# A change to a kernel

A Trainium2 kernel in raw Bass. Each change is traced through the code before it is run; then its result is given, and at the end why.

## The inputs

From the reference program:

~~~python
kernel_name = 'mk_seq_postln_d1_jaxref_r4_920df3'
_drawn_inputs = setup_inputs
def setup_inputs(seed: int=0):
    np.random.seed(seed)
    _w = jnp.asarray
    def _L0_attn_setup():
        import jax, jax.numpy as jnp
        import numpy as np
        B, T, C, H = (2, 512, 256, 16)
        HS = C // H
        def _rope_cos_sin(t, hs):
            pos = jnp.arange(t, dtype=jnp.float32)[:, None]
            i = jnp.arange(1, hs // 2 + 1, dtype=jnp.float32)[None]
            theta = 1.0 / 10000.0 ** (2.0 * (i - 1.0) / hs)
            ang = pos * theta
            return (jnp.cos(ang), jnp.sin(ang))
        def _apply_rope(u, cos, sin):
            u2 = u.reshape(*u.shape[:-1], HS // 2, 2)
            x0, x1 = (u2[..., 0], u2[..., 1])
            c = cos[None, None]
            s = sin[None, None]
            r0 = x0 * c - x1 * s
            r1 = x0 * s + x1 * c
            return jnp.stack([r0, r1], axis=-1).reshape(u.shape)
        key = jax.random.key(seed)
        ks = jax.random.split(key, 5)
        return {'x': jax.random.normal(ks[0], (B, T, C), dtype=jnp.float32), 'W_qkv': jax.random.normal(ks[1], (C, 3 * C), dtype=jnp.float32) * 0.02, 'b_qkv': jax.random.normal(ks[2], (3 * C,), dtype=jnp.float32) * 0.02, 'W_proj': jax.random.normal(ks[3], (C, C), dtype=jnp.float32) * 0.02, 'b_proj': jax.random.normal(ks[4], (C,), dtype=jnp.float32) * 0.02}
    _L0_attn_in = _L0_attn_setup()
    def _L0_ffn_setup():
        import jax, jax.numpy as jnp
        import numpy as np
        B, S, D = (4, 512, 256)
        E = 8
        DFF = 1024
        CAP_FACTOR = 1.25
        key = jax.random.key(seed)
        ks = jax.random.split(key, 4)
        std_gate = float(np.sqrt(0.1 / D))
        inputs = jax.random.normal(ks[0], (B, S, D), dtype=jnp.float32)
        gate_w = jax.random.normal(ks[1], (E, D), dtype=jnp.float32) * std_gate
        w1 = jax.random.normal(ks[2], (E, D, DFF), dtype=jnp.float32) * (1.0 / np.sqrt(D))
        b1 = jnp.zeros((E, DFF), dtype=jnp.float32)
        w2 = jax.random.normal(ks[3], (E, DFF, D), dtype=jnp.float32) * (1.0 / np.sqrt(DFF))
        b2 = jnp.zeros((E, D), dtype=jnp.float32)
        return {'inputs': inputs, 'gate_w': gate_w, 'w1': w1, 'b1': b1, 'w2': w2, 'b2': b2}
    _L0_ffn_in = _L0_ffn_setup()
    _d = {'L0_attn_x': _L0_attn_in['x'], 'L0_attn_W_qkv': _L0_attn_in['W_qkv'], 'L0_attn_b_qkv': _L0_attn_in['b_qkv'], 'L0_attn_W_proj': _L0_attn_in['W_proj'], 'L0_attn_b_proj': _L0_attn_in['b_proj'], 'L0_ffn_gate_w': _L0_ffn_in['gate_w'], 'L0_ffn_w1': _L0_ffn_in['w1'], 'L0_ffn_b1': _L0_ffn_in['b1'], 'L0_ffn_w2': _L0_ffn_in['w2'], 'L0_ffn_b2': _L0_ffn_in['b2']}
    _x0 = _d['L0_attn_x']
    _d['L0_attn_x'] = jax.random.normal(jax.random.fold_in(jax.random.key(seed), 1), (2, 2048, 256), dtype=_x0.dtype)
    del _x0
    return _d
def setup_inputs(seed=0):
    import zlib
    import numpy as np
    out = dict(_drawn_inputs(seed))
    spreads = {'L0_ffn_b1': (0.0, 0.569), 'L0_ffn_b2': (0.0, 0.406)}
    factors = {'L0_attn_W_qkv': 6.14, 'L0_attn_b_qkv': 4.281, 'L0_attn_W_proj': 3.342}
    for name, (base, spread) in spreads.items():
        noise = np.random.default_rng([zlib.crc32(name.encode()), seed]).standard_normal(out[name].shape)
        drawn = base * np.exp(spread * noise) if base else spread * noise
        out[name] = jnp.asarray(drawn.astype(out[name].dtype))
    for name, factor in factors.items():
        out[name] = (out[name] * factor).astype(out[name].dtype)
    return out
~~~

## The kernel

This version passes the check below. Parts that the changes do not touch are left out, as marked.

~~~python
import math
from contextlib import ExitStack
import numpy as np
import concourse.bass as bass
from concourse import mybir
F32 = mybir.dt.float32
BF16 = mybir.dt.bfloat16
F32R = mybir.dt.float32r
U32 = mybir.dt.uint32
ALU = mybir.AluOpType
ACT = mybir.ActivationFunctionType
AX = mybir.AxisListType
P = 128
B, T, C, H = 2, 2048, 256, 16
HS = C // H
KT = C // P
E, DFF = 8, 1024
CAP = math.ceil(1.25 * B * T / E)
CHUNK = 512
NCH = T // CHUNK
TPC = CHUNK // P
QKG = 2 * C // P
SCALE = 1.0 / math.sqrt(HS)
EPS = 1e-5
TERMS = [(0, 0), (0, 1), (1, 0), (1, 1), (0, 2), (2, 0)]
NTERM = len(TERMS)
SROWS = NTERM * HS
NPIECE = 3
KROWS = SROWS + NPIECE
HPU = 4
NG = H // HPU
UNITS = B * NG
VW = HS + 1
OW = P // HPU
LOWEST = -3.0e38
def in_register(engine, value):
    return value if isinstance(value, int) else engine.to_reg(value)
ORDER = range(NCH - 1, -1, -1)
STEPS = [(c, kb, max(0, kb * P - c * CHUNK)) for c in ORDER for kb in range(TPC * (c + 1))]
NSTEP = len(STEPS)
LAST = [max(n for n, s in enumerate(STEPS) if s[0] == c) for c in range(NCH)]
DIAG = [n for n, (c, kb, _) in enumerate(STEPS) if kb >= TPC * c]
NQT = T // P
NPROB = 4
LAG = 2
# ... lines 46 to 57 left out
        before = ORDER[at - 1]
# ... lines 59 to 63 left out
ITEMS, FOLD_AFTER, TURN_AT = max_items()
NRING = len(ITEMS)
NMAXROW = HPU * TPC
assert NRING % 3 == 0
LEAD = TURN_AT[NCH - 1] + 10
# ... lines 69 to 77 left out
            done += cost[m % NRING]
            m += 1
        plan.append((start, m))
    assert m == LEAD + NRING
    return plan
PLAN = max_plan()
def project_and_attend(nc, x, wqk, wv, bqk, rope_cos, rope_sin, ident, store_d, load_d, causal, o_d, no_rows,
                       slots_d):
    with ExitStack() as ctx:
        def sb(name, shape, dt=F32, own=ctx):
            return own.enter_context(nc.sbuf_tensor(name, shape, dt))
        def ps(name, shape, dt=F32, own=ctx):
            return own.enter_context(nc.psum_tensor(name, shape, dt))
        def sem(name):
            return ctx.enter_context(nc.semaphore(name))
        id_s = sb("p1_id", [P, P])
# ... lines 94 to 97 left out
        part_max = sb("part_max", [P, NQT, HPU, NCH])
        row_max = [sb(f"row_max{c}", [P, NMAXROW]) for c in range(NCH)]
        max_neg = [sb(f"max_neg{c}", [NMAXROW, P]) for c in range(NCH)]
        max_rest = sb("max_rest", [NMAXROW, P])
        max_rows = [[sb(f"max_rows{c}_{piece}", [NMAXROW, P], BF16) for piece in range(NPIECE)] for c in range(NCH)]
        bqk_s = sb("bqk_s", [P, QKG])
        rest_s = [sb(f"rest_s{i}", [P, QKG, CHUNK]) for i in range(2)]
        hi1 = sb("hi1", [P, QKG, CHUNK], BF16)
        mid = [sb(f"mid{i}", [P, QKG, CHUNK], BF16) for i in range(2)]
        low = [sb(f"low{i}", [P, QKG, CHUNK], BF16) for i in range(2)]
        with ExitStack() as early:
            wqk_s = sb("wqk_s", [P, KT, 2 * C], own=early)
            wv_s = sb("wv_s", [P, KT, C], own=early)
            cos_s = sb("cos_s", [P, T], own=early)
            sin_s = sb("sin_s", [P, T], own=early)
            xT = [sb(f"xT{i}", [P, KT, CHUNK], own=early) for i in range(2)]
            xin = [sb(f"xin{i}", [P, TPC, C], own=early) for i in range(2)]
            prod = [sb(f"prod{i}", [P, 4, CHUNK], own=early) for i in range(2)]
            roped_s = [sb(f"roped_s{i}", [P, QKG, CHUNK], own=early) for i in range(2)]
            hi = [sb("hi0", [P, QKG, CHUNK], BF16, own=early), hi1]
            psP = ps("psP", [P, QKG, CHUNK], own=early)
            psT = ps("psT", [P, KT, CHUNK], own=early)
            psV = ps("psV", [P, TPC, C], own=early)
        scratch = sb("scratch", [P, HPU, CHUNK])
        q_stack.append(sb("q_stack1", [P, NCH, HPU, CHUNK], BF16))
        k_stack.append(sb("k_stack1", [P, NCH, HPU, CHUNK], BF16))
        probs = [sb(f"probs{i}", [P, HPU, CHUNK]) for i in range(NPROB)]
        o_s = [sb(f"o_s{i}", [P, CHUNK]) for i in range(2)]
        scores = [ps(f"scores{p}", [P, 2, CHUNK]) for p in range(2)]
        ring = [ps(f"ring{i}", [P, CHUNK]) for i in range(3)]
        out_p = ps("out_p", [P, CHUNK])
        id_loaded = sem("id_loaded")
        mask_loaded = sem("mask_loaded")
        first_loaded = sem("first_unit_loaded")
        v_ones_set = sem("v_ones_set")
# ... lines 133 to 145 left out
        low_ready = sem("low_ready")
        v_ready = sem("v_ready")
        pieces_stored = [sem(f"pieces_stored{i}") for i in range(2)]
        CHUNKS = B * NCH
        PIECE_DMAS = 16 * NPIECE * QKG
# ... lines 151 to 159 left out
        o_stored = [sem(f"o_stored{i}") for i in range(2)]
# ... lines 161 to 166 left out
        N_LOAD = 2 * NTERM
        MAX_DMAS = 16 * NPIECE
        MAX_PRIMED = [1 + MAX_DMAS] + [1] * (NCH - 1)
        N_CUT = NPIECE + 1
        block = ctx.enter_context(nc.Block())
        @block.sync
        def _(sp):
            def load_x(n):
                if n >= 2:
                    sp.wait_ge(x_turned, n - 1)
                sp.dma_start(xin[n % 2][:], x[n // NCH, n % NCH]).then_inc(x_loaded[n % 2], 16)
            def store_piece(n, piece, g):
                k, ready, tile = ((0, hi_ready, hi), (1, mid_ready, mid), (2, low_ready, low))[piece]
                cols = slice(n % NCH * CHUNK, (n % NCH + 1) * CHUNK)
                sp.wait_ge(ready, QKG * n + g + 1)
                sp.dma_start(store_d[n // NCH, k, g // 2, g % 2, :, :, cols],
                             tile[n % 2][:, g, :]).then_inc(pieces_stored[n % 2], 16)
            def load_first_unit(row_groups):
                for r in row_groups:
                    rows = slice(r * HS, (r + 1) * HS)
                    for stack, side, piece in ((q_stack, 0, TERMS[r][0]), (k_stack, 1, TERMS[r][1])):
                        sp.dma_start(stack[0][rows], load_d[0, piece, side, 0].rearrange(
                            "d j (c t) -> d c j t", t=CHUNK)).then_inc(first_loaded, 16)
            for semaphore in (o_copied, *o_stored, pair_read):
                sp.sem_inc(semaphore, 1)
            sp.sem_inc(pv_done, NPROB)
            for c in range(NCH):
                sp.sem_inc(max_loaded[c], MAX_PRIMED[c])
            sp.dma_start(id_s[:], ident).then_inc(id_loaded, 16)
            load_x(0)
            sp.dma_start(wqk_s[:], wqk).then_inc(wqk_loaded, 16)
            sp.dma_start(bqk_s[:], bqk).then_inc(wqk_loaded, 16)
            for part, cols in enumerate((slice(0, CHUNK), slice(CHUNK, T))):
                sp.dma_start(cos_s[:, cols], rope_cos[:, cols]).then_inc(rope_loaded[part], 16)
                sp.dma_start(sin_s[:, cols], rope_sin[:, cols]).then_inc(rope_loaded[part], 16)
                if part == 0:
                    sp.dma_start(wv_s[:], wv).then_inc(wv_loaded, 16)
                    load_x(1)
            sp.dma_start(mask_s[:], causal).then_inc(mask_loaded, 16)
            for n in range(CHUNKS):
                if n + 2 < CHUNKS:
                    load_x(n + 2)
                for piece, side in ((0, 0), (0, 1), (1, 0), (2, 0)):
                    for g in (2 * side, 2 * side + 1):
                        store_piece(n, piece, g)
                for piece in (1, 2):
                    for g in (2, 3):
                        store_piece(n, piece, g)
                if n == NCH:
                    for i in range(2):
                        sp.wait_ge(pieces_stored[i], PIECE_DMAS * NCH // 2)
                    load_first_unit(range(0, NTERM // 2))
                if n == NCH + 1:
                    load_first_unit(range(NTERM // 2, NTERM))
            def load_chunk(b, g, i, c):
                cols = slice(c * CHUNK, (c + 1) * CHUNK)
                for r, (qp, kp) in enumerate(TERMS):
                    rows = slice(r * HS, (r + 1) * HS)
                    for stack, side, piece in ((q_stack, 0, qp), (k_stack, 1, kp)):
                        sp.dma_start(stack[i][rows, c],
                                     load_d[b, piece, side, g, :, :, cols]).then_inc(stack_loaded[i][c], 16)
            def load_max(c, i, uses):
                sp.wait_ge(max_cut[c], N_CUT * uses)
                for pc in range(NPIECE):
                    sp.dma_start(q_stack[i][SROWS + pc:SROWS + pc + 1, c], max_rows[c][pc][:]).then_inc(max_loaded[c], 16)
            def store_o(u, b, g, c):
                copied = in_register(sp, 1 + NCH * u + NCH - c)
                sp.wait_ge(o_copied, copied)
                sp.dma_start(o_d[NCH * b + c, g], o_s[c % 2][:]).then_inc(o_stored[c % 2], 16)
            def unit(u, b, g, i, last, two_ahead):
                for c in (2, 1):
                    load_max(c, i, u + 1)
                store_o(u, b, g, 3)
                blocks = slice(u * E * NBLK // UNITS, (u + 1) * E * NBLK // UNITS)
                sp.dma_start(slots_d[:, blocks], no_rows[:, blocks]).then_inc(slots_filled, 16)
                if two_ahead:
                    load_chunk(two_ahead[0], two_ahead[1], i, 3)
                load_max(0, i, u + 2)
                store_o(u, b, g, 2)
                if two_ahead:
                    load_chunk(two_ahead[0], two_ahead[1], i, 2)
                if not last:
                    load_max(3, 1 - i, u + 2)
                for c in (1, 0):
                    store_o(u, b, g, c)
                    if two_ahead:
                        load_chunk(two_ahead[0], two_ahead[1], i, c)
            load_max(3, 0, 1)
            sp.wait_ge(x_turned, CHUNKS)
            sp.wait_ge(v_projected, 2 * CHUNKS)
            sp.wait_ge(multiplied, 8 * CHUNKS)
            sp.wait_ge(roped, QKG * CHUNKS)
            for i in range(2):
                sp.wait_ge(pieces_stored[i], PIECE_DMAS * CHUNKS // 2)
            for c in ORDER:
                load_chunk(0, 1, 1, c)
            half = NG // 2
            for k in range(0, half):
                for i in range(2):
# ... lines 266 to 273 left out
            for i in range(2):
                sp.wait_ge(o_stored[i], 1 + 16 * UNITS * NCH // 2)
        @block.tensor
        def _(pe):
            def turn(n):
# ... lines 279 to 285 left out
                last.then_inc(x_turned, 1)
            def project_side(n, side):
                for g in (2 * side, 2 * side + 1):
                    if n:
                        pe.wait_ge(multiplied, 8 * (n - 1) + 4 * side + 2 * (g % 2 + 1))
                    for kt in range(KT):
                        last = nc.tensor.matmul(psP[:, g, :], wqk_s[:, kt, g * P:(g + 1) * P], xT[n % 2][:, kt, :],
# ... lines 293 to 315 left out
            def score_pair(u, i, n, p):
                c, kb, off = STEPS[n]
                if u == 0 and n == 0:
                    pe.wait_ge(multiplied, 8 * CHUNKS)
                pe.wait_ge(exp_done[p], NSTEP * u + n)
                for hh in range(2):
# ... lines 322 to 327 left out
            def pv_step(u, i, n):
# ... lines 329 to 334 left out
                if u == 0 and n == 0:
                    pe.wait_ge(v_ready, 2 * CHUNKS)
                    pe.wait_ge(out_cleared, 1)
                if kb == 0:
# ... lines 339 to 344 left out
            def max_item(u, i, m, uses):
# ... lines 346 to 351 left out
                if u == 0 and m == 2:
                    pe.wait_ge(v_ready, 2 * CHUNKS - 1)
                if u or m >= 3:
                    pe.wait_ge(ring_read, NRING * u + m - 2)
# ... lines 356 to 361 left out
            def turn_maxima(c, u, m):
                pe.wait_ge(folded[c], u + 1)
                pe.wait_ge(ring_read, NRING * u + m - 2)
                nc.tensor.transpose(ring[m % 3][0:NMAXROW, 0:P], row_max[c][:], id_s[:]).then_inc(ring_full, 1)
            def maxima(u, i, uses, first, stop):
                for m in range(first, stop):
# ... lines 368 to 394 left out
            def unit(u, i, uses, ahead):
                for n in range(LAG, NSTEP):
                    step(u, i, uses, n, ahead, (u, i, n - LAG))
                for n in range(NSTEP - LAG, NSTEP):
                    if ahead:
                        step(u + 1, 1 - i, uses[1:], n + LAG - NSTEP, ahead, (u, i, n))
                    else:
                        pv_step(u, i, n)
# ... lines 403 to 464 left out
            def unit(u, follows):
                for n in range(NSTEP):
                    exp_step(u, n)
                    if n == LAG - 1 and follows:
                        copy_o(u - 1, 0)
                    for c in ORDER:
                        if n - LAG == LAST[c]:
                            copy_o(u, c)
# ... lines 473 to 479 left out
        def _(dve):
# ... lines 481 to 520 left out
            rest(CHUNKS - 1, 1)
            dve.wait_ge(v_ready, 2 * CHUNKS)
            nc.vector.memset(out_p[:], 0.0).then_inc(out_cleared, 1)
            dve.wait_ge(folded[0], 1)
# ... lines 525 to 575 left out
        def _(pool):
            nc.gpsimd.memset(k_stack[0][SROWS:KROWS], 1.0).then_inc(ones_set, 1)
            pool.wait_ge(ones_set, 1)
            for n in range(CHUNKS):
                if n >= 2:
                    pool.wait_ge(pieces_stored[n % 2], PIECE_DMAS * (n // 2))
                for g in range(QKG):
                    pool.wait_ge(mid_ready, QKG * n + g + 1)
                    nc.gpsimd.tensor_tensor(low[n % 2][:, g, :], rest_s[n % 2][:, g, :], mid[n % 2][:, g, :],
                                            ALU.subtract).then_inc(low_ready, 1)
            pool.wait_ge(x_turned, CHUNKS)
            pool.wait_ge(v_projected, 2 * CHUNKS)
            pool.wait_ge(multiplied, 8 * CHUNKS)
            pool.wait_ge(roped, QKG * CHUNKS)
            pool.wait_ge(low_ready, QKG * CHUNKS)
            nc.gpsimd.memset(k_stack[1][SROWS:KROWS], 1.0).then_inc(ones_set, 1)
            pool.wait_ge(ones_set, 2)
            def cut_maxima(c, u, m):
                first, second, third = (rows[:] for rows in max_rows[c])
                pool.wait_ge(max_loaded[c], 1 + MAX_DMAS * u)
                pool.wait_ge(ring_read, NRING * u + m + 1)
                nc.gpsimd.tensor_copy(first, max_neg[c][:]).then_inc(max_cut[c], 1)
                pool.wait_ge(max_cut[c], N_CUT * u + 1)
                nc.gpsimd.tensor_tensor(max_rest[:], max_neg[c][:], first, ALU.subtract).then_inc(max_cut[c], 1)
                pool.wait_ge(max_cut[c], N_CUT * u + 2)
                nc.gpsimd.tensor_copy(second, max_rest[:]).then_inc(max_cut[c], 1)
                pool.wait_ge(max_cut[c], N_CUT * u + 3)
                nc.gpsimd.tensor_tensor(third, max_rest[:], second, ALU.subtract).then_inc(max_cut[c], 1)
            def mask(u, n):
                off = STEPS[n][2]
                for p in range(2):
                    pool.wait_ge(exp_done[p], NSTEP * u + n + 1)
                block_ = probs[n % NPROB][:, :, off:off + P]
                nc.gpsimd.affine_select(out=block_, in_=block_, compare_op=ALU.is_ge, fill=0.0, base=0,
                                        pattern=[[0, HPU], [1, P]], channel_multiplier=-1).then_inc(masked, 1)
            for m in range(LEAD):
                if isinstance(ITEMS[m], int):
                    cut_maxima(ITEMS[m], 0, m)
            for u in range(0, UNITS):
                for n, (first, stop) in enumerate(PLAN):
                    if n in DIAG:
                        mask(u, n)
                    for m in range(first, stop):
                        v, k = u + m // NRING, m % NRING
                        if isinstance(ITEMS[k], int) and (v < UNITS or k == TURN_AT[0]):
                            cut_maxima(ITEMS[k], v, k if v < UNITS else 0)
RW = C + 4
PROB, TOKEN = C, C + 1
NOWHERE = 1.0e6
TILES = B * T // P
NBLK = CAP // P
FT = DFF // P
assert CAP == NBLK * P
def project_and_gate(nc, x, o_d, wproj, bproj, bv, gate, ident, before, ones, prefer, slot_base, tok0, slots_d, out_d,
                     w_whole, w_first):
    with ExitStack() as ctx:
        def sb(name, shape, dt=F32):
            return ctx.enter_context(nc.sbuf_tensor(name, shape, dt))
        def ps(name, shape, dt=F32):
            return ctx.enter_context(nc.psum_tensor(name, shape, dt))
        def sem(name):
            return ctx.enter_context(nc.semaphore(name))
        wproj_s = sb("wproj_s", [P, KT, C])
        bproj_s = sb("bproj_s", [P, C])
        bv_s = sb("bv_s", [P, KT, P])
        bias_s = sb("bias_s", [P, C])
        gate_s = sb("gate_s", [P, KT, E])
        id_s = sb("p3_id", [P, P])
        before_s = sb("before_s", [P, P], BF16)
        ones_s = sb("ones_s", [P, P], BF16)
        prefer_s = sb("prefer_s", [P, TPC, E])
        slot_base_s = sb("slot_base_s", [P, TPC, E])
        token_s = sb("token_s", [P, TPC])
        eps_s = sb("eps_s", [P, 1])
        primer = sb("p3_primer", [2, P])
        count_s = sb("count_s", [P, E])
        o_s = [sb(f"p3_o{i}", [P, NG, CHUNK]) for i in range(2)]
        x_s = [sb(f"p3_x{i}", [P, TPC, C]) for i in range(2)]
        xb = [sb(f"xb{i}", [P, TPC, C]) for i in range(2)]
        rden = [sb(f"rden{i}", [P, H]) for i in range(2)]
        y_s = [sb(f"y_s{i}", [P, H, HS]) for i in range(2)]
        yT = [sb(f"yT{i}", [P, KT, P]) for i in range(2)]
        res = [sb(f"res{i}", [P, TPC, C]) for i in range(2)]
        stats = [sb(f"stats{i}", [P, 6]) for i in range(2)]
# ... lines 660 to 686 left out
        psC = [ps(f"psC{i}", [P, CHUNK]) for i in range(2)]
        psD = ps("psD", [P, KT, CHUNK])
        psL = ps("psL", [P, CHUNK])
        logits = psL[:, 0:TPC * E].rearrange("p (t e) -> p t e", e=E)
        ranks = psL[:, 64:64 + TPC * E].rearrange("p (t e) -> p t e", e=E)
        counts = psL[:, 128:128 + E]
        w_loaded = sem("w3_loaded")
        w_first_loaded = sem("w_first_loaded")
        set_up = sem("set_up")
        v_bias_projected = sem("v_bias_projected")
        bias_ready = sem("bias_ready")
        loaded = [sem(f"loaded{i}") for i in range(2)]
        o_turned = sem("o_turned")
        y_ready = sem("y_ready")
        y_turned = sem("y_turned")
        yT_ready = sem("yT_ready")
        projected = sem("projected")
        xb_ready = sem("xb_ready")
# ... lines 705 to 723 left out
        ranks_ready = sem("ranks_ready")
        slots_ready = sem("slots_ready")
        rows_sent = [sem(f"rows_sent{i}") for i in range(2)]
        NC3 = B * NCH
        n_w = 11
        N_GATE = 15
        primed = (plain_ready, *plain_stored, res_ready, slots_ready, yT_ready, y_ready)
        block = ctx.enter_context(nc.Block())
        @block.sync
        def _(sp):
            for semaphore in primed:
                sp.sem_inc(semaphore, 1)
            def load(n, i):
                sp.dma_start(o_s[i][:], o_d[n]).then_inc(loaded[i], 16)
                sp.dma_start(x_s[i][:], x[n]).then_inc(loaded[i], 16)
            def load_two_ahead(n, i):
                turned, summed = in_register(sp, TPC * (n + 1)), in_register(sp, n + 1)
                sp.wait_ge(w_loaded, 16 * (n_w - 1))
                sp.wait_ge(o_turned, turned)
                sp.wait_ge(xb_ready, summed)
                load(n + 2, i)
            def store(n, i):
                done = in_register(sp, 1 + TPC * (n + 1))
                sp.wait_ge(w_loaded, 16 * (n_w - 1))
                sp.wait_ge(plain_ready, done)
                sp.dma_start(out_d[n], plain[i][:]).then_inc(plain_stored[i], 16)
            load(0, 0)
            for dst, src in ((id_s, ident), (bproj_s, bproj), (wproj_s, wproj), (bv_s, bv), (gate_s, gate), (before_s, before),
                             (ones_s, ones), (prefer_s, prefer), (slot_base_s, slot_base), (token_s, tok0)):
                sp.dma_start(dst[:], src).then_inc(w_loaded, 16)
            load(1, 1)
            load_two_ahead(0, 0)
            for k in range(0, NC3 // 2 - 2):
                for i in (1, 0):
                    n = 2 * k + 2 - i
                    load_two_ahead(n, i)
                    store(n - 1, 1 - i)
            load_two_ahead(NC3 - 3, 1)
            for dst, src in zip(w_whole, w_first):
                sp.dma_start(dst[:], src).then_inc(w_first_loaded, 16)
            for n in range(NC3 - 4, NC3):
                store(n, n % 2)
            for i in range(2):
                sp.wait_ge(plain_stored[i], 1 + 16 * NC3 // 2)
            sp.wait_ge(w_first_loaded, 32)
        @block.tensor
        def _(pe):
            pe.wait_ge(w_loaded, 16 * (n_w - 1))
            for kt in range(KT):
                last = nc.tensor.matmul(psD[:, 0, 0:C], bv_s[:, kt, :], wproj_s[:, kt, :],
                                        start=(kt == 0), stop=(kt == KT - 1))
            last.then_inc(v_bias_projected, 1)
            def turn_o(n, i, h, t):
                if t == 0:
                    pe.wait_ge(loaded[i], 32 * (h + 1))
                if not (isinstance(n, int) and n == 0 and t < 2):
                    pe.wait_ge(y_ready, 1 + TPC * n + t - 1)
# ... lines 781 to 860 left out
            both(NC3 - 1, 1, NC3 // 2 - 1, None)
            turn_x1(NC3 - 1, 1)
            gate_logits(NC3 - 1)
            rank_chunk(NC3 - 1)
        @block.scalar
        def _(act):
            act.wait_ge(w_loaded, 16 * (n_w - 1))
            act.wait_ge(set_up, 2)
            def copy_yT(n, t):
                act.wait_ge(y_turned, TPC * n + t + 1)
                nc.scalar.activation(yT[t % 2][:], psB[:], ACT.Copy).then_inc(yT_ready, 1)
            def first_root(n, i):
                act.wait_ge(mv_ready, TPC * (n + 1))
# ... lines 874 to 909 left out
            second_root(NC3 - 1, 1)
            copy_x1T(NC3 - 1)
            plain_rows(NC3 - 1, 1, NC3 // 2 - 1, range(TPC))
            exponentials(NC3 - 1)
        @block.vector
        def _(dve):
            nc.vector.memset(eps_s[:], EPS).then_inc(set_up, 1)
            nc.vector.memset(count_s[:], 0.0).then_inc(set_up, 1)
            for i in range(2):
                nc.vector.memset(rows[i][:, :, C:RW], 0.0).then_inc(set_up, 1)
            dve.wait_ge(set_up, 4)
            dve.wait_ge(w_loaded, 16 * (n_w - 1))
            dve.wait_ge(v_bias_projected, 1)
            nc.vector.tensor_tensor(bias_s[:], psD[:, 0, 0:C], bproj_s[:], ALU.add).then_inc(bias_ready, 1)
            def normalise(n, t):
                m = TPC * n + t
# ... lines 926 to 1033 left out
            choose(NC3 - 1)
            place(NC3 - 1, 1)
        @block.gpsimd
        def _(pool):
            for i in range(2):
                nc.gpsimd.dma_start(primer[i:i + 1, :], ident[i:i + 1, :]).then_inc(rows_sent[i], 16)
            pool.wait_ge(w_loaded, 16 * (n_w - 1))
            pool.wait_ge(bias_ready, 1)
            def add_bias(n, i, h):
                pool.wait_ge(loaded[i], 32 * (h + 1))
                if not (isinstance(n, int) and n == 0):
                    pool.wait_ge(res_ready, 1 + TPC * (n - 1))
                nc.gpsimd.tensor_tensor(xb[i][:], x_s[i][:], bias_s[:].unsqueeze(1).to_broadcast([P, TPC, C]),
                                        ALU.add).then_inc(xb_ready, 1)
            def send(n, i):
                done = in_register(pool, 1 + (n + 1))
                pool.wait_ge(w_loaded, 16 * (n_w - 1))
                pool.wait_ge(slots_ready, done)
                for t in range(TPC):
                    nc.gpsimd.indirect_dma_start(
                        slots_d, bass.IndirectOffsetOnAxis(ap=slot[i][:, t:t + 1], axis=0),
                        rows[i][:, t, :], None, bounds_check=E * CAP - 1, oob_is_err=False,
                    ).then_inc(rows_sent[i], 16)
            add_bias(0, 0, 0)
            add_bias(1, 1, 0)
            for k in range(0, NC3 // 2 - 1):
                add_bias(2 * k + 2, 0, k + 1)
                send(2 * k, 0)
                add_bias(2 * k + 3, 1, k + 1)
                send(2 * k + 1, 1)
            for n in (NC3 - 2, NC3 - 1):
                send(n, n % 2)
            for i in range(2):
                pool.wait_ge(rows_sent[i], 16 + 16 * TPC * NC3 // 2)
def experts(nc, slots_d, w_whole, w1, b1, w2, b2, ident, out_d):
    with ExitStack() as ctx:
        def sb(name, shape, dt=F32):
            return ctx.enter_context(nc.sbuf_tensor(name, shape, dt))
        def ps(name, shape, dt=F32):
            return ctx.enter_context(nc.psum_tensor(name, shape, dt))
        def sem(name):
            return ctx.enter_context(nc.semaphore(name))
        id_s = sb("p4_id", [P, P])
# ... lines 1077 to 1099 left out
        PARTS = [(0, 3), (3, NBLK)]
        PAIRS = [(blk, kt) for blk in range(NBLK) for kt in range(KT)]
        TURNS = [PAIRS[k:k + 4] for k in range(0, len(PAIRS), 4)]
        NT = len(TURNS)
        ALL_TURNS = range(NT)
        TURNS_AT = {2: (0, 1), 3: (2,)}
        TURNS_AFTER = {0: (0, 1), 2: (2,)}
        CUTS = [(0, slice(0, 1)), (0, slice(1, KT)), (1, slice(0, FT // 2)), (1, slice(FT // 2, FT))]
        NCUT = len(CUTS)
        UP_CUTS = {1: 0, 2: 1}
        DOWN_CUTS = {2: 2, 5: 3}
        const_loaded = sem("p4_const")
        eps_set = sem("p4_eps_set")
        w_loaded = sem("p4_w")
# ... lines 1114 to 1135 left out
        def _(sp):
            def load_weights(e):
                for dst, src in zip(w_whole, (w1, w2)):
                    sp.dma_start(dst[:], src[e]).then_inc(w_loaded, 16)
            def load_rows(e, i):
                for dst, src in ((xe, slots_d), (b1_s, b1), (b2_s, b2)):
                    sp.dma_start(dst[i][:], src[e]).then_inc(xe_loaded[i], 16)
            sp.dma_start(id_s[:], ident).then_inc(const_loaded, 16)
            load_rows(0, 0)
            load_rows(1, 1)
            sp.wait_ge(w_lo_ready, NCUT)
            load_weights(1)
            for k in range(0, E // 2 - 1):
                for i in range(2):
                    e = 2 * k + i
                    cut = in_register(sp, NCUT * (e + 2))
                    used = in_register(sp, NBLK * (e + 1))
                    sp.wait_ge(const_loaded, 16)
                    sp.wait_ge(z_ready, used)
                    load_rows(e + 2, i)
                    sp.wait_ge(const_loaded, 16)
                    sp.wait_ge(w_lo_ready, cut)
                    load_weights(e + 2)
# ... lines 1159 to 1217 left out
        def _(act):
            def take_turn(e, i, groups):
                for s in groups:
                    group = TURNS[s]
                    act.wait_ge(turned, NT * e + s + 1)
                    nc.scalar.activation(x_hi[i][:, 4 * s:4 * s + len(group), :].rearrange("p a q -> p (a q)"),
                                         psX[s % 2][:, 0:len(group) * P], ACT.Copy).then_inc(x_hi_ready, 1)
            def relu(e, i):
                for ft in range(FT):
                    for part, (b0, b1_) in enumerate(PARTS):
                        act.wait_ge(up_done, 2 * (FT * e + ft) + part + 1)
                        if part == 0 and not (isinstance(e, int) and e == 0 and ft < 2):
                            act.wait_ge(h_lo_ready, FT * e + ft - 1)
                        nc.scalar.activation(h_whole[ft % 2][:, b0 * P:b1_ * P],
                                             psH[2 * (ft % 2) + part][:, 0:(b1_ - b0) * P],
                                             ACT.Relu, bias=b1_s[i][:, ft:ft + 1]).then_inc(relu_done, 1)
            def cut_weights(e, i, piece):
                if piece == 0 and not (isinstance(e, int) and e == 0):
                    act.wait_ge(w_loaded, 32 * e)
                m, part = CUTS[piece]
                nc.scalar.activation(w_hi[i][m][:, part, :], w_whole[m][:, part, :],
                                     ACT.Copy).then_inc(w_hi_ready, 1)
            def deviation(e, blk):
                act.wait_ge(mv_ready, NBLK * e + blk + 1)
                nc.scalar.activation(std[blk % 2][:], mv[blk % 2][:, 1:2], ACT.Sqrt,
                                     bias=eps_s[:]).then_inc(std_ready, 1)
            def expert(e, i):
                relu(e, i)
                for blk in range(NBLK):
                    if blk < NCUT:
                        cut_weights(e + 1, 1 - i, blk)
                    deviation(e, blk)
                    take_turn(e + 1, 1 - i, TURNS_AFTER.get(blk, ()))
            act.wait_ge(eps_set, 1)
            for piece in range(NCUT):
                cut_weights(0, 0, piece)
            take_turn(0, 0, ALL_TURNS)
            expert(0, 0)
            for k in range(0, E // 2 - 1):
                for i in range(2):
                    expert(2 * k + 1 + i, 1 - i)
            relu(E - 1, 1)
            for blk in range(NBLK):
                deviation(E - 1, blk)
        @block.vector
        def _(dve):
# ... lines 1264 to 1270 left out
            def cut_weights(e, i, piece):
                m, part = CUTS[piece]
                dve.wait_ge(w_hi_ready, NCUT * e + piece + 1)
                nc.vector.tensor_tensor(w_lo[i][m][:, part, :], w_whole[m][:, part, :], w_hi[i][m][:, part, :],
                                        ALU.subtract).then_inc(w_lo_ready, 1)
            def cut_hidden(e, i):
                for ft in range(FT):
                    if ft in DOWN_CUTS:
                        cut_weights(e, i, DOWN_CUTS[ft])
                    dve.wait_ge(relu_done, 2 * (FT * e + ft + 1))
                    nc.vector.tensor_copy(h_hi[:, ft, :], h_whole[ft % 2][:]).then_inc(h_hi_ready, 1)
                    dve.wait_ge(h_hi_ready, FT * e + ft + 1)
                    nc.vector.tensor_tensor(h_lo[:, ft, :], h_whole[ft % 2][:], h_hi[:, ft, :],
                                            ALU.subtract).then_inc(h_lo_ready, 1)
# ... lines 1285 to 1304 left out
            def finish(e, i, uses, last=False):
                dve.wait_ge(xe_loaded[i], 48 * uses)
                dve.wait_ge(sent[i], 16 + 16 * NBLK * (uses - 1))
                nc.vector.tensor_copy(token[i][:], xe[i][:, :, TOKEN]).then_inc(token_ready, 1)
                for blk in range(NBLK):
# ... lines 1310 to 1330 left out
        def _(pool):
            for i in range(2):
                nc.gpsimd.dma_start(primer[i:i + 1, :], ident[i:i + 1, :]).then_inc(sent[i], 16)
            def expert(e, i):
                for blk in range(NBLK):
                    if blk == 0:
                        listed = in_register(pool, e + 1)
                        done = in_register(pool, NBLK * e + 1)
                        pool.wait_ge(eps_set, 1)
                        pool.wait_ge(token_ready, listed)
                    else:
                        done = in_register(pool, NBLK * e + blk + 1)
                        pool.wait_ge(eps_set, 1)
                    pool.wait_ge(fin_ready, done)
                    nc.gpsimd.indirect_dma_start(
                        out_d, bass.IndirectOffsetOnAxis(ap=token[i][:, blk:blk + 1], axis=0),
                        fin[i][:, blk, :], None, bounds_check=B * T - 1, oob_is_err=False,
                    ).then_inc(sent[i], 16)
            for k in range(0, E // 2 - 1):
                for i in range(2):
                    expert(2 * k + i, i)
            expert(E - 2, 0)
            expert(E - 1, 1)
            for i in range(2):
                pool.wait_ge(sent[i], 16 + 16 * NBLK * (E // 2))
def constants():
    bf = mybir.dt.np(BF16)
    row = np.arange(P)
# ... lines 1359 to 1361 left out
    causal = np.zeros((P, CHUNK), np.float32)
    causal[:, CHUNK - P:] = np.where(row[:, None] >= row[None], 0.0, LOWEST)
    no_row = np.zeros((P, RW), np.float32)
# ... lines 1365 to 1375 left out
        "slot_base": np.broadcast_to((CAP * np.arange(E)).astype(np.float32), (P, TPC, E)).copy(),
        "tok0": (row[:, None] + P * np.arange(TPC)[None]).astype(np.float32),
    }
def program(nc, a, out, scratch):
    x = a["x"].rearrange("b (c t p) d -> b c p t d", t=TPC, p=P)
    pieces, o, slots = scratch
    project_and_attend(nc, x, a["wqk"].rearrange("(k p) n -> p k n", p=P), a["wv"].rearrange("(k p) n -> p k n", p=P),
                       a["bqk"], a["rope_cos"], a["rope_sin"], a["ident"],
                       pieces.rearrange("b n (s h f i) t -> b n s f h i t", s=2, h=H, f=2),
                       pieces.rearrange("b n (s g j d) t -> b n s g d j t", s=2, g=NG, j=HPU), a["causal"], o,
                       a["no_row"].unsqueeze(1).to_broadcast([P, E * NBLK, RW]),
                       slots.rearrange("(n p) w -> p n w", p=P))
    w1, w2 = a["w1"].rearrange("e (k p) n -> e p k n", p=P), a["w2"].rearrange("e (f p) n -> e p f n", p=P)
    with (nc.sbuf_tensor("w1_whole", [P, KT, DFF], F32) as w1_whole,
          nc.sbuf_tensor("w2_whole", [P, FT, C], F32) as w2_whole):
        w_whole = (w1_whole, w2_whole)
        project_and_gate(nc, x.rearrange("b c p t d -> (b c) p t d"), o.rearrange("n g p q -> n p g q"),
                         a["wproj"].rearrange("(k p) n -> p k n", p=P), a["bproj"], a["bv"],
                         a["gate"].rearrange("(k p) e -> p k e", p=P), a["ident"], a["before"], a["ones16"],
                         a["prefer"], a["slot_base"], a["tok0"], slots,
                         out.rearrange("b (c t p) d -> (b c) p t d", t=TPC, p=P), w_whole, (w1[0], w2[0]))
        experts(nc, slots.rearrange("(e n p) w -> e p n w", e=E, p=P), w_whole, w1, a["b1"], w2, a["b2"],
                a["ident"], out.rearrange("b t d -> (b t) d"))
def kernel(L0_attn_x, L0_attn_W_qkv, L0_attn_b_qkv, L0_attn_W_proj, L0_attn_b_proj, L0_ffn_gate_w,
           L0_ffn_w1, L0_ffn_b1, L0_ffn_w2, L0_ffn_b2):
    import concourse.bacc as bacc
# ... lines 1402 to 1421 left out
    a = {k: nc.dram_tensor(k, v.shape, mybir.dt.from_np(v.dtype), kind="ExternalInput").ap() for k, v in arrays.items()}
    out = nc.dram_tensor("out", [B, T, C], F32, kind="ExternalOutput").ap()
    scratch = [nc.dram_tensor(n, s, dt, kind="Internal").ap() for n, s, dt in (
# ... lines 1425 to 1429 left out
~~~

## The check

Each version is built for the chip and then run in the instruction-level simulator with its race detector on. The run must end, and the outputs must be finite and agree with the reference within bounds. A version can fail by a data race, a semaphore race, a deadlock, NaN or inf, wrong values, a read of memory that it has not written, or a refusal by the build. The simulator fills memory that was never written with NaN and refuses most reads of bytes that still belong to an earlier tile.

## Change 1, to the kernel above

~~~diff
--- before.py
+++ after.py
@@ -81,8 +81,27 @@
     assert m == LEAD + NRING
     return plan
 PLAN = max_plan()
+class GateTensors:
+    def __init__(self, nc, kept):
+        def sb(name, shape, dt=F32):
+            return kept.enter_context(nc.sbuf_tensor(name, shape, dt, side="right"))
+        self.wproj_s = sb("wproj_s", [P, KT, C])
+        self.bproj_s = sb("bproj_s", [P, C])
+        self.bv_s = sb("bv_s", [P, KT, P])
+        self.gate_s = sb("gate_s", [P, KT, E])
+        self.id_s = sb("p3_id", [P, P])
+        self.before_s = sb("before_s", [P, P], BF16)
+        self.ones_s = sb("ones_s", [P, P], BF16)
+        self.prefer_s = sb("prefer_s", [P, TPC, E])
+        self.slot_base_s = sb("slot_base_s", [P, TPC, E])
+        self.token_s = sb("token_s", [P, TPC])
+        self.o_s = [sb(f"p3_o{i}", [P, NG, CHUNK]) for i in range(2)]
+        self.x_s = [sb(f"p3_x{i}", [P, TPC, C]) for i in range(2)]
+        self.constants = ((self.id_s, "ident"), (self.wproj_s, "wproj"), (self.bv_s, "bv"), (self.bproj_s, "bproj"),
+                          (self.gate_s, "gate"), (self.before_s, "before"), (self.ones_s, "ones16"),
+                          (self.prefer_s, "prefer"), (self.slot_base_s, "slot_base"), (self.token_s, "tok0"))
 def project_and_attend(nc, x, wqk, wv, bqk, rope_cos, rope_sin, ident, store_d, load_d, causal, o_d, no_rows,
-                       slots_d):
+                       slots_d, kept, gate_srcs, gate_loaded):
     with ExitStack() as ctx:
         def sb(name, shape, dt=F32, own=ctx):
             return own.enter_context(nc.sbuf_tensor(name, shape, dt))
@@ -101,10 +120,6 @@
         max_rest = sb("max_rest", [NMAXROW, P])
         max_rows = [[sb(f"max_rows{c}_{piece}", [NMAXROW, P], BF16) for piece in range(NPIECE)] for c in range(NCH)]
         bqk_s = sb("bqk_s", [P, QKG])
-        rest_s = [sb(f"rest_s{i}", [P, QKG, CHUNK]) for i in range(2)]
-        hi1 = sb("hi1", [P, QKG, CHUNK], BF16)
-        mid = [sb(f"mid{i}", [P, QKG, CHUNK], BF16) for i in range(2)]
-        low = [sb(f"low{i}", [P, QKG, CHUNK], BF16) for i in range(2)]
         with ExitStack() as early:
             wqk_s = sb("wqk_s", [P, KT, 2 * C], own=early)
             wv_s = sb("wv_s", [P, KT, C], own=early)
@@ -114,7 +129,10 @@
             xin = [sb(f"xin{i}", [P, TPC, C], own=early) for i in range(2)]
             prod = [sb(f"prod{i}", [P, 4, CHUNK], own=early) for i in range(2)]
             roped_s = [sb(f"roped_s{i}", [P, QKG, CHUNK], own=early) for i in range(2)]
-            hi = [sb("hi0", [P, QKG, CHUNK], BF16, own=early), hi1]
+            hi = [sb(f"hi{i}", [P, QKG, CHUNK], BF16, own=early) for i in range(2)]
+            rest_s = [sb(f"rest_s{i}", [P, QKG, CHUNK], own=early) for i in range(2)]
+            mid = [sb(f"mid{i}", [P, QKG, CHUNK], BF16, own=early) for i in range(2)]
+            low = [sb(f"low{i}", [P, QKG, CHUNK], BF16, own=early) for i in range(2)]
             psP = ps("psP", [P, QKG, CHUNK], own=early)
             psT = ps("psT", [P, KT, CHUNK], own=early)
             psV = ps("psV", [P, TPC, C], own=early)
@@ -123,6 +141,7 @@
         k_stack.append(sb("k_stack1", [P, NCH, HPU, CHUNK], BF16))
         probs = [sb(f"probs{i}", [P, HPU, CHUNK]) for i in range(NPROB)]
         o_s = [sb(f"o_s{i}", [P, CHUNK]) for i in range(2)]
+        held = GateTensors(nc, kept)
         scores = [ps(f"scores{p}", [P, 2, CHUNK]) for p in range(2)]
         ring = [ps(f"ring{i}", [P, CHUNK]) for i in range(3)]
         out_p = ps("out_p", [P, CHUNK])
@@ -206,18 +225,19 @@
             for n in range(CHUNKS):
                 if n + 2 < CHUNKS:
                     load_x(n + 2)
-                for piece, side in ((0, 0), (0, 1), (1, 0), (2, 0)):
+                for side in range(2):
                     for g in (2 * side, 2 * side + 1):
+                        store_piece(n, 0, g)
+                if NCH <= n < NCH + NTERM // 2:
+                    for i in range(2):
+                        sp.wait_ge(pieces_stored[i], PIECE_DMAS * NCH // 2)
+                    load_first_unit((2 * (n - NCH), 2 * (n - NCH) + 1))
+                for piece in (1, 2):
+                    for g in (0, 1):
                         store_piece(n, piece, g)
                 for piece in (1, 2):
                     for g in (2, 3):
                         store_piece(n, piece, g)
-                if n == NCH:
-                    for i in range(2):
-                        sp.wait_ge(pieces_stored[i], PIECE_DMAS * NCH // 2)
-                    load_first_unit(range(0, NTERM // 2))
-                if n == NCH + 1:
-                    load_first_unit(range(NTERM // 2, NTERM))
             def load_chunk(b, g, i, c):
                 cols = slice(c * CHUNK, (c + 1) * CHUNK)
                 for r, (qp, kp) in enumerate(TERMS):
@@ -233,7 +253,18 @@
                 copied = in_register(sp, 1 + NCH * u + NCH - c)
                 sp.wait_ge(o_copied, copied)
                 sp.dma_start(o_d[NCH * b + c, g], o_s[c % 2][:]).then_inc(o_stored[c % 2], 16)
+            def load_for_gate():
+                w_loaded, loaded = gate_loaded
+                for i in range(2):
+                    sp.wait_ge(o_stored[i], 1 + 16 * NG * NCH // 2)
+                for n in range(2):
+                    sp.dma_start(held.o_s[n][:], gate_srcs["o"][n]).then_inc(loaded[n], 16)
+                    sp.dma_start(held.x_s[n][:], gate_srcs["x"][n]).then_inc(loaded[n], 16)
+                for dst, name in held.constants:
+                    sp.dma_start(dst[:], gate_srcs[name]).then_inc(w_loaded, 16)
             def unit(u, b, g, i, last, two_ahead):
+                if last:
+                    load_for_gate()
                 for c in (2, 1):
                     load_max(c, i, u + 1)
                 store_o(u, b, g, 3)
@@ -256,6 +287,7 @@
             sp.wait_ge(v_projected, 2 * CHUNKS)
             sp.wait_ge(multiplied, 8 * CHUNKS)
             sp.wait_ge(roped, QKG * CHUNKS)
+            sp.wait_ge(low_ready, QKG * CHUNKS)
             for i in range(2):
                 sp.wait_ge(pieces_stored[i], PIECE_DMAS * CHUNKS // 2)
             for c in ORDER:
@@ -619,6 +651,7 @@
                         v, k = u + m // NRING, m % NRING
                         if isinstance(ITEMS[k], int) and (v < UNITS or k == TURN_AT[0]):
                             cut_maxima(ITEMS[k], v, k if v < UNITS else 0)
+        return held
 RW = C + 4
 PROB, TOKEN = C, C + 1
 NOWHERE = 1.0e6
@@ -626,8 +659,7 @@
 NBLK = CAP // P
 FT = DFF // P
 assert CAP == NBLK * P
-def project_and_gate(nc, x, o_d, wproj, bproj, bv, gate, ident, before, ones, prefer, slot_base, tok0, slots_d, out_d,
-                     w_whole, w_first):
+def project_and_gate(nc, x, o_d, held, gate_loaded, ident, slots_d, out_d, w_whole, w_first):
     with ExitStack() as ctx:
         def sb(name, shape, dt=F32):
             return ctx.enter_context(nc.sbuf_tensor(name, shape, dt))
@@ -635,22 +667,13 @@
             return ctx.enter_context(nc.psum_tensor(name, shape, dt))
         def sem(name):
             return ctx.enter_context(nc.semaphore(name))
-        wproj_s = sb("wproj_s", [P, KT, C])
-        bproj_s = sb("bproj_s", [P, C])
-        bv_s = sb("bv_s", [P, KT, P])
+        wproj_s, bproj_s, bv_s, gate_s, id_s = held.wproj_s, held.bproj_s, held.bv_s, held.gate_s, held.id_s
+        before_s, ones_s, prefer_s = held.before_s, held.ones_s, held.prefer_s
+        slot_base_s, token_s, o_s, x_s = held.slot_base_s, held.token_s, held.o_s, held.x_s
         bias_s = sb("bias_s", [P, C])
-        gate_s = sb("gate_s", [P, KT, E])
-        id_s = sb("p3_id", [P, P])
-        before_s = sb("before_s", [P, P], BF16)
-        ones_s = sb("ones_s", [P, P], BF16)
-        prefer_s = sb("prefer_s", [P, TPC, E])
-        slot_base_s = sb("slot_base_s", [P, TPC, E])
-        token_s = sb("token_s", [P, TPC])
         eps_s = sb("eps_s", [P, 1])
         primer = sb("p3_primer", [2, P])
         count_s = sb("count_s", [P, E])
-        o_s = [sb(f"p3_o{i}", [P, NG, CHUNK]) for i in range(2)]
-        x_s = [sb(f"p3_x{i}", [P, TPC, C]) for i in range(2)]
         xb = [sb(f"xb{i}", [P, TPC, C]) for i in range(2)]
         rden = [sb(f"rden{i}", [P, H]) for i in range(2)]
         y_s = [sb(f"y_s{i}", [P, H, HS]) for i in range(2)]
@@ -690,12 +713,11 @@
         logits = psL[:, 0:TPC * E].rearrange("p (t e) -> p t e", e=E)
         ranks = psL[:, 64:64 + TPC * E].rearrange("p (t e) -> p t e", e=E)
         counts = psL[:, 128:128 + E]
-        w_loaded = sem("w3_loaded")
+        w_loaded, loaded = gate_loaded
         w_first_loaded = sem("w_first_loaded")
         set_up = sem("set_up")
         v_bias_projected = sem("v_bias_projected")
         bias_ready = sem("bias_ready")
-        loaded = [sem(f"loaded{i}") for i in range(2)]
         o_turned = sem("o_turned")
         y_ready = sem("y_ready")
         y_turned = sem("y_turned")
@@ -747,11 +769,6 @@
                 sp.wait_ge(w_loaded, 16 * (n_w - 1))
                 sp.wait_ge(plain_ready, done)
                 sp.dma_start(out_d[n], plain[i][:]).then_inc(plain_stored[i], 16)
-            load(0, 0)
-            for dst, src in ((id_s, ident), (bproj_s, bproj), (wproj_s, wproj), (bv_s, bv), (gate_s, gate), (before_s, before),
-                             (ones_s, ones), (prefer_s, prefer), (slot_base_s, slot_base), (token_s, tok0)):
-                sp.dma_start(dst[:], src).then_inc(w_loaded, 16)
-            load(1, 1)
             load_two_ahead(0, 0)
             for k in range(0, NC3 // 2 - 2):
                 for i in (1, 0):
@@ -1379,20 +1396,24 @@
 def program(nc, a, out, scratch):
     x = a["x"].rearrange("b (c t p) d -> b c p t d", t=TPC, p=P)
     pieces, o, slots = scratch
-    project_and_attend(nc, x, a["wqk"].rearrange("(k p) n -> p k n", p=P), a["wv"].rearrange("(k p) n -> p k n", p=P),
-                       a["bqk"], a["rope_cos"], a["rope_sin"], a["ident"],
-                       pieces.rearrange("b n (s h f i) t -> b n s f h i t", s=2, h=H, f=2),
-                       pieces.rearrange("b n (s g j d) t -> b n s g d j t", s=2, g=NG, j=HPU), a["causal"], o,
-                       a["no_row"].unsqueeze(1).to_broadcast([P, E * NBLK, RW]),
-                       slots.rearrange("(n p) w -> p n w", p=P))
+    x3, o3 = x.rearrange("b c p t d -> (b c) p t d"), o.rearrange("n g p q -> n p g q")
+    gate_srcs = {"o": o3, "x": x3, "wproj": a["wproj"].rearrange("(k p) n -> p k n", p=P),
+                 "gate": a["gate"].rearrange("(k p) e -> p k e", p=P),
+                 **{name: a[name] for name in ("ident", "bv", "bproj", "before", "ones16", "prefer", "slot_base", "tok0")}}
     w1, w2 = a["w1"].rearrange("e (k p) n -> e p k n", p=P), a["w2"].rearrange("e (f p) n -> e p f n", p=P)
-    with (nc.sbuf_tensor("w1_whole", [P, KT, DFF], F32) as w1_whole,
-          nc.sbuf_tensor("w2_whole", [P, FT, C], F32) as w2_whole):
-        w_whole = (w1_whole, w2_whole)
-        project_and_gate(nc, x.rearrange("b c p t d -> (b c) p t d"), o.rearrange("n g p q -> n p g q"),
-                         a["wproj"].rearrange("(k p) n -> p k n", p=P), a["bproj"], a["bv"],
-                         a["gate"].rearrange("(k p) e -> p k e", p=P), a["ident"], a["before"], a["ones16"],
-                         a["prefer"], a["slot_base"], a["tok0"], slots,
+    with ExitStack() as kept:
+        gate_loaded = (kept.enter_context(nc.semaphore("w3_loaded")),
+                       [kept.enter_context(nc.semaphore(f"loaded{i}")) for i in range(2)])
+        held = project_and_attend(nc, x, a["wqk"].rearrange("(k p) n -> p k n", p=P), a["wv"].rearrange("(k p) n -> p k n", p=P),
+                                  a["bqk"], a["rope_cos"], a["rope_sin"], a["ident"],
+                                  pieces.rearrange("b n (s h f i) t -> b n s f h i t", s=2, h=H, f=2),
+                                  pieces.rearrange("b n (s g j d) t -> b n s g d j t", s=2, g=NG, j=HPU), a["causal"], o,
+                                  a["no_row"].unsqueeze(1).to_broadcast([P, E * NBLK, RW]),
+                                  slots.rearrange("(n p) w -> p n w", p=P),
+                                         kept, gate_srcs, gate_loaded)
+        w_whole = (kept.enter_context(nc.sbuf_tensor("w1_whole", [P, KT, DFF], F32)),
+                   kept.enter_context(nc.sbuf_tensor("w2_whole", [P, FT, C], F32)))
+        project_and_gate(nc, x3, o3, held, gate_loaded, a["ident"], slots,
                          out.rearrange("b (c t p) d -> (b c) p t d", t=TPC, p=P), w_whole, (w1[0], w2[0]))
         experts(nc, slots.rearrange("(e n p) w -> e p n w", e=E, p=P), w_whole, w1, a["b1"], w2, a["b2"],
                 a["ident"], out.rearrange("b t d -> (b t) d"))
~~~

### Trace

1. Hunks in order.
   - A `GateTensors` class allocates twelve kinds of gate tensor with `side="right"`.
   - `project_and_attend` takes `kept`, `gate_srcs` and `gate_loaded`.
   - `rest_s`, `hi1`, `mid` and `low` move into `early`.
   - `held` is created after `o_s`.
   - Piece stores are regrouped, and `load_first_unit` runs at n = 4, 5, 6.
   - `load_for_gate` is added at the start of the last unit.
   - SP gains a wait on `low_ready`.
   - `return held` is added.
   - `project_and_gate` takes its tensors and three semaphores from outside and loses its initial loads.
   - `program` keeps everything in `kept`.

2. Layout of `early`, bytes per partition from its base: wqk_s 0-4096, wv_s to 6144, cos_s to 14336, sin_s to 22528, xT to 30720, xin to 38912, prod to 55296, roped_s to 71680, hi0 to 75776, hi1 to 79872, rest_s to 96256, mid to 104448, low to 112640. Afterwards: scratch 0-8192, q_stack1 to 24576, k_stack1 to 40960, probs to 73728, o_s[0] to 75776, o_s[1] to 77824. Up to hi0 the relative offsets match the earlier version. The one new left-side overlap is o_s[1] on hi1.

3. Can o_s[1] be written while chunk 7's hi1 is still being stored? The first write is `copy_o(0, 3)`, at n - LAG = LAST[3] = 15, so n = 17, after `exp_step(0, 17)`. Steps 16 and 17 belong to chunk 2. Their q rows SROWS.. are filled by `load_max(2, ...)`, which SP issues inside `unit`, after `sp.wait_ge(pieces_stored[i], PIECE_DMAS * CHUNKS // 2)`, that is 768 = 4 chunks x 192. `load_max(3, 0, 1)` sits before those waits, but it feeds only steps 0-15. The PE wait on `max_loaded[2]` is in left-out lines (chunk_waits). The priming of 1 for c = 2 leaves its 48 to come from these DMAs. Step 16 needs those bytes, so the chain from piece stores to o_s[1] holds on the printed side.

4. The right side: wproj 2048, bproj 1024, bv 1024, gate 64, id 512, before 256, ones 256, prefer 128, slot_base 128, token 16, o_s 16384, x_s 8192, total 30032. It may fall on the top of the former `early` area, most likely on low. Who wrote there? The Pool wrote low, and store DMAs read it. Before any held DMA, SP waits x_turned, v_projected, multiplied, roped, `low_ready` 32 and both pieces_stored at 768. `low_ready` covers the Pool writes and its reads of rest_s and mid; the 768s cover the store reads. That overlap is closed.

5. Space: several phase-one tensors are in left-out lines, so no exact total can be formed. The early peak barely changes, since the moved 38-odd KiB was live then anyway, and after `early` it is gone while 30032 is added. In experts, held stays alive. The visible large buffers there (w_whole, w_hi, w_lo, xe, hidden pieces, fin) come to roughly 110 KiB, so 30 KiB more stays under 208 KiB.

6. Store order: before, (0,0),(0,1),(1,0),(2,0), then pieces 1 and 2 with g 2, 3. After: piece 0 with g 0-3, pieces 1, 2 with g 0, 1, then g 2, 3. This is the same sequence, 12 stores a chunk.

7. Can the wait at n = 4 for `pieces_stored[0] >= 384` be met by chunk 4's own four stores while a chunk 2 store is in flight? The Trainium skill's DMA page warns that DMAs sharing a semaphore can fill each other's count. Chunk 4 stores need `hi_ready` for chunk 4, whose producer must overwrite hi[0] that chunk 2's stores read. Its wait is in cut_hi, left out; the Pool's printed twin is `pool.wait_ge(pieces_stored[n % 2], PIECE_DMAS * (n // 2))` = 384 at n = 4. The old place had all twelve chunk 4 stores ahead of the same wait, so exposure shrinks. `pieces_stored[1]` at n = 4 has exactly 24 x 16 = 384 outstanding, so it is exact. At n = 5 and 6 both counts have already been passed.

8. Row groups: n = 4 gives (0, 1), n = 5 (2, 3), n = 6 (4, 5); NTERM // 2 = 3 trips, 12 DMAs, 192 on `first_loaded`, as before. DRAM read is batch 0, written by chunks 0-3. Could the PE wait for first_loaded before chunk 6's projection and deadlock? ring[0] and ring[1] stand on psT's banks, free only after the last turn; the exact PE order is left out, though SP's n = 6 loads now need only chunk 6's hi pieces. Nothing printed makes a cycle.

9. `load_for_gate`: wait 1 + 16*4*4//2 = 129 on each o_stored. By the start of unit 7, up to 14 stores per parity are issued, 225. Can later stores fill in for an early one? Each store of o_s[c % 2] follows a copy_o that overwrites the same buffer, and `o_stored` primed at 1 is its reuse counter; that wait is in copy_o, left out, but the buffer demands it. With one store in flight per parity, 129 means the first eight have landed. Units 0-3 are batch 0 (`load_chunk(0, 1, 1, c)` is unit 1), two stores per parity each: eight. Sources o[0] and o[1] are n = 0, 1, all g, batch 0. Unit 7's later stores go to n >= 4, so DRAM bytes are disjoint. The calls to `unit` are left out; `last` is taken as its name and the `load_max(3, ...)` guard say.

10. Counts: ten constants give w_loaded 160 = 16 * (n_w - 1). loaded[0] and loaded[1] reach 32 each, matching `loaded[i], 32 * (h + 1)` at h = 0. Every key in `held.constants` exists in gate_srcs: wproj, gate and the eight plain names. Constants now land before project_and_gate rather than in it, with their destinations the same objects.

11. Phase two readers: PE waits w_loaded then loaded[i]; Pool `add_bias` waits loaded[i]; ACT and DVE wait w_loaded. `load_two_ahead(0, 0)` waits w_loaded 160, o_turned 4 and xb_ready 1 before overwriting o_s[0] and x_s[0]. The semaphores live in `kept`, outside phase one's stack, so they are not handed back between phases. Bytes of held lie on the right, and w1_whole and w2_whole enter on the left after phase one's tensors are released.

12. Names: `id_s`, `before_s`, `ones_s`, `prefer_s`, `slot_base_s`, `token_s`, `gate_s` and the rest are rebound; the removed parameters were read in printed code only by the removed loads, while `ident` remains for `primer`. `x` remains for `load`. `held` is a local assigned before the sync body runs. New DMAs are fp32 to fp32 and bf16 to bf16 from SP, without cast.

13. Weighing: no fault was reached. The riskiest new access is the o_s[1] write over hi1, closed by SP's full pieces_stored waits ahead of `load_max(2, ...)`; next is the early read of o_d, closed by the 129 waits. The residual doubt lies in left-out waits and the builder's handling of right-side allocation. The forecast is a pass.

Verdict before the run: it passes the check (chance of passing: 82 in 100).

### Result

The version failed with a semaphore race.

~~~text
SemaphoreRace: DVE (I-14908) increments semaphore 166:y_ready from 2 to 3 and is not ordered after PE (I-14066)'s wait for it >= 2, which can be met by SP (I-13991) (incremented it to 1) and also by this update: on hardware the wait may pass after either.
~~~

## Trying a fix

The message concerns `y_ready`: PE (I-14066) waits for 2. SP (I-13991) supplies 1 by priming; DVE (I-14908) takes the count from 2 to 3. The wait means prime plus one DVE increment, but two DVE increments alone also reach 2. Formerly SP primed first and then issued the initial loads, so every engine's wait for `w_loaded` 160 put it behind the priming. Deleting those loads from `project_and_gate` cut that order, since `load_for_gate` fills `w_loaded` in phase one. The repair must order all engines after the priming. A further SP increment of `w_loaded`, counted through `n_w`, reaches every existing wait at once.

~~~diff
--- before.py
+++ after.py
@@ -748,5 +748,5 @@
         rows_sent = [sem(f"rows_sent{i}") for i in range(2)]
         NC3 = B * NCH
-        n_w = 11
+        n_w = 12
         N_GATE = 15
         primed = (plain_ready, *plain_stored, res_ready, slots_ready, yT_ready, y_ready)
@@ -756,4 +756,5 @@
             for semaphore in primed:
                 sp.sem_inc(semaphore, 1)
+            sp.sem_inc(w_loaded, 16)
             def load(n, i):
                 sp.dma_start(o_s[i][:], o_d[n]).then_inc(loaded[i], 16)
~~~

Ten loads give 160 and SP adds 16 after the priming, so each wait for 16 * (12 - 1) = 176 needs both. PE, ACT, DVE and Pool all make that wait before their phase-two work on primed semaphores, and no further increment of `w_loaded` follows. `max_loaded` already mixes SP increments with DMA counts. The risks are a left-out use of `n_w` and a later fault that this one hid; both look small. Chance of passing: 86 in 100.

The patched version passed the check.

The run confirms that the order restored through `w_loaded` is enough for the check; the patched version was not run on a chip. The patch cures the fault. The early loads of `load_for_gate` stay, and DVE's four memsets and Pool's two primer DMAs still run ahead of the wait. It gives up only that the other engines may pass their waits on `w_loaded` before SP's priming. Nothing printed shows another place to mend. The message reports only `y_ready`. The place of PE's wait rests partly on left-out lines: `turn_o` holds the only printed wait on `y_ready`, and left-out PE lines may hold another for 2. The message asks for an order of DVE's increment alone, so "must order all engines" claims more than it shows.

## Why change 1 failed

An increment that a wait for at least a count did not count, and that could meet the wait in place of one it counted, is safe only if it is ordered after that wait, or after the increments that the wait counted. Here the priming is one of those counted. Before the change, each constant DMA's completion carried the priming with it, because SP had primed before issuing the DMA.

By the code's arithmetic only the checker objects. The missing increment only makes a wait demand more real ones, so it passes later, and SP's priming waits on nothing in its block. This was not run on a chip.

The trace in hindsight. Step 11 stopped short. It listed "PE waits w_loaded then loaded[i]" and "ACT and DVE wait w_loaded", and asked only whether the data had landed. It did not ask what else those waits ordered. Step 10 likewise checked only the counts 160 and 32, the source keys and the destinations. Its claim that the constants "now land before project_and_gate" is also unsupported: the printed phase-one code only issues those DMAs, and the printed waits on `w_loaded` are in `project_and_gate`. No step visited phase two's `primed` or its `sp.sem_inc(semaphore, 1)`.

The removed `load(0, 0)` and the constant loop stood after that priming loop on SP, and `load_two_ahead(0, 0)` is the first load left there. That showed before the run that the tie was lost, and the patched version puts it back. Step 13 therefore placed its residual doubt wrongly, in left-out waits and right-side allocation: the lost order shows in printed lines.

Step 5's "38-odd KiB" is also wrong: `rest_s` 16384, `mid` 8192, `low` 8192 and `hi1` 4096 give 36864 bytes, which is 36 KiB. Its "roughly 110 KiB" for `experts` is too low: those buffers come to about 140 KiB, and it calls buffers visible whose allocations, `w_whole` apart, are not printed. Step 8's claim that the n = 6 loads need "only chunk 6's hi pieces" overlooks that SP must first pass the `mid_ready` and `low_ready` waits of chunks 4 and 5.

To carry over. When DMAs move out of a block whose other engines wait on their semaphore, list what the issuing engine did before them, priming increments above all. For each wait that counts such an increment, check that every increment of that semaphore which the wait does not count, and which could meet the wait in place of one that it counts, is still ordered after the wait, or after all the increments that it counts.
